# A change to a kernel

A Trainium2 kernel in Tile for eight cores. Each change is traced through the code before it is run; then its result is given, and at the end why.

## The inputs

From the reference program:

~~~python
kernel_name = 'mk_decoder_preln_d1_seqx_r4_855813'
~~~

The reference program's inputs, by name, type and shape, before any split over the cores:

~~~text
x: bfloat16 [8, 112, 512]
ctx_512: bfloat16 [8, 375, 128]
L0_attn_Wq: bfloat16 [512, 512]
L0_attn_bq: bfloat16 [512]
L0_attn_Wk: bfloat16 [512, 512]
L0_attn_bk: bfloat16 [512]
L0_attn_Wv: bfloat16 [512, 512]
L0_attn_bv: bfloat16 [512]
L0_attn_Wo: bfloat16 [512, 512]
L0_attn_bo: bfloat16 [512]
L0_xattn_Wq: bfloat16 [512, 512]
L0_xattn_Wkv_expand: bfloat16 [1024, 128]
L0_xattn_Wout: bfloat16 [512, 512]
L0_ffn_w_gating: bfloat16 [2, 512, 2048]
L0_ffn_w_linear: bfloat16 [2048, 512]
~~~

## The kernel

This version passes the check below.

~~~python
import numpy as np
import ml_dtypes
from concourse import mybir
from concourse.libnrt import PhysicalAddress, get_dma_mask_from_physical, logical_to_physical_core_id
from concourse.kernels.custom_comms.operand import DstId, remote_transfer
A = mybir.AluOpType
F = mybir.ActivationFunctionType
BF = mybir.dt.bfloat16
F32 = mybir.dt.float32
F16 = mybir.dt.float16
I16 = mybir.dt.int16
ET = mybir.EngineType
T = 112
E = 512
SC = 1.0 / float(np.sqrt(32.0))
ALL = ("core_a", "core_b", "hbm")
def input_shard_spec():
    return {
        "x": (ALL, None, None),
        "ctx_512": (ALL, None, None),
        "L0_xattn_Wq": (("core_a", "core_b"), "hbm"),
        "L0_xattn_Wout": (("core_a", "core_b"), "hbm"),
        "L0_xattn_Wkv_expand": (ALL, None),
        "L0_ffn_w_gating": (None, None, ALL),
        "L0_ffn_w_linear": (ALL, None),
    }
def _consts():
    p = np.arange(128)
    bf = ml_dtypes.bfloat16
    eye = np.eye(128, dtype=np.float32)
    perm = np.zeros((128, 128), np.float16)
    perm[p, p ^ 1] = 1.0
    pos = np.arange(T, dtype=np.float32)[None, :]
    theta = np.power(np.float32(10000.0), -(((p % 32) // 2) * 2).astype(np.float32) / 32)[:, None]
    cos = np.cos(pos * theta).astype(np.float16)
    sin = (np.sin(pos * theta) * np.where(p % 2 == 0, 1.0, -1.0)[:, None]).astype(np.float16)
    q = p[:, None]
    k = np.arange(T)[None, :]
    m = np.where(k > q, -1e30, 0.0).astype(bf)
    mt = np.where(q > k, -1e30, 0.0).astype(bf)
    a = np.concatenate([eye.astype(np.float16).view(np.int16), eye.astype(bf).view(np.int16)], axis=1)
    b = np.concatenate([x.view(np.int16) for x in (perm, cos, sin)], axis=1)
    d = np.concatenate([x.view(np.int16) for x in ((-eye).astype(bf), m, mt)], axis=1)
    return [np.ascontiguousarray(t) for t in (a, b, d, eye)]
def kernel(tc, ins, outs):
    nc = tc.nc
    V, S, P, PE, SY = nc.vector, nc.scalar, nc.gpsimd, nc.tensor, nc.sync
    out = outs[0]
    tabs = _consts()
    ca_d, cb_d, cd_d, ce_d = [nc.inline_tensor(t, name=f"ctab_{i}") for i, t in enumerate(tabs)]
    with tc.sbuf_pool(name="sb", bufs=1) as sb, tc.psum_pool(name="ps", bufs=1) as psp:
        def bank(i, shape, dt=F32):
            return psp.tile(shape, dt, tag=f"b{i}", name=f"b{i}", bufs=1)
        xin = sb.tile([T, E], BF, name="xin")
        ca = sb.tile([128, tabs[0].shape[1]], I16, name="ca")
        cbt = sb.tile([128, tabs[1].shape[1]], I16, name="cbt")
        cdt = sb.tile([128, tabs[2].shape[1]], I16, name="cdt")
        i32 = sb.tile([128, 128], F32, name="i32")
        wq = sb.tile([128, 4, E], BF, name="wq")
        wk = sb.tile([128, 4, E], BF, name="wk")
        wv = [sb.tile([128, 2, E], BF, name=f"wv{i}") for i in range(2)]
        wo = sb.tile([128, 4, E], BF, name="wo")
        brow = sb.tile([128, E], BF, name="brow")
        sel = sb.tile([128, 4, T], F16, name="sel")
        ctx = sb.tile([T, 128], BF, name="ctx")
        xw_in = sb.tile([128, 5, 128], BF, name="xw_in")
        xw_raw = sb.tile([128, 5, 128], BF, name="xw_raw")
        g_raw = sb.tile([128, 2, 4, 256], BF, name="g_raw")
        l_raw = sb.tile([128, 2, E], BF, name="l_raw")
        g_q = [sb.tile([128, 2, 4, 128], BF, name=f"g_q{h}") for h in range(2)]
        l_q = [sb.tile([128, E], BF, name=f"l_q{h}") for h in range(2)]
        xw = sb.tile([128, 8, 5, 128], BF, name="xw")
        gw = [sb.tile([128, 8, 2, 4, 128], BF, name=f"gw{h}") for h in range(2)]
        lw = [sb.tile([128, 8, E], BF, name=f"lw{h}") for h in range(2)]
        fin = [sb.tile([T, 8, 256], BF, name=f"fin{i}") for i in range(2)]
        fo = [sb.tile([T, 256], BF, name=f"fo{i}") for i in range(2)]
        wz = sb.tile([128, E], F16, name="wz")
        mhalf = sb.tile([128, 1], F32, name="mhalf")
        scr = sb.tile([1, 1], F32, name="scr")
        v1 = sb.tile([T, 16, 33], F16, name="v1")
        v2 = sb.tile([T, 16, 33], F16, name="v2")
        ident, identb = ca[:, 0:128].bitcast(F16), ca[:, 128:256].bitcast(BF)
        perm = cbt[:, 0:128].bitcast(F16)
        cos, sin = cbt[:, 128:240].bitcast(F16), cbt[:, 240:352].bitcast(F16)
        negi = cdt[:, 0:128].bitcast(BF)
        mask, maskt = cdt[:, 128:240].bitcast(BF), cdt[:, 240:352].bitcast(BF)
        hs = [slice(0, 256), slice(256, 512)]
        def warm(b, n, cols=E):
            t = bank(b, [128, E])
            for _ in range(n):
                PE.matmul(t[:, 0:cols], lhsT=wz[:, 0:128], rhs=wz[:, 0:cols], start=True, stop=True)
        def ln_stats(srcs):
            n = len(srcs)
            st = sb.tile([T, n, V.BN_STATS_DIM], F32, name="st", bufs=3)
            mv = sb.tile([T, 2], F32, name="mv", bufs=3)
            ve = sb.tile([T, 1], F32, name="ve", bufs=3)
            rstd = sb.tile([T, 1], F32, name="rstd", bufs=3)
            for i, x in enumerate(srcs):
                V.bn_stats(out=st[:, i], in_=x)
            V.bn_aggr(out=mv[:], in_=st[:])
            V.tensor_scalar(out=ve[:], in0=mv[:, 1:2], scalar1=1e-5, scalar2=None, op0=A.add)
            P.tensor_tensor(out=rstd[:], in0=ve[:], in1=mhalf[0:T], op=A.pow)
            return mv[:, 0:1], rstd[:, 0:1]
        def center(xr, mean, name):
            xc = [sb.tile([T, 256], F16, name=f"{name}{i}") for i in range(2)]
            V.tensor_scalar(out=xc[0][:], in0=xr[0][:], scalar1=mean, scalar2=None, op0=A.subtract)
            S.activation(out=xc[1][:], in_=xr[1][:], func=F.Identity, bias=mean, scale=-1.0)
            return xc
        def transpose_signed(xc, dst, b0, b1):
            for i, b in enumerate((b0, b1)):
                tp = bank(b, [128, 2, T])
                for c in range(2):
                    PE.matmul(tp[:, c, :], lhsT=xc[i][:, c * 128:(c + 1) * 128], rhs=(identb, negi)[i][0:T, 0:T], start=True, stop=True)
                (V.tensor_copy if i == 0 else S.copy)(out=dst[:, 2 * i:2 * i + 2, :], in_=tp[:])
        def row_bcast(rstd, b):
            rb = bank(b, [128, T])
            PE.matmul(rb[:], lhsT=rstd.to_broadcast([T, 128]), rhs=i32[0:T, 0:T], start=True, stop=True)
            rbs = sb.tile([128, T], F32, name="rbs")
            S.copy(out=rbs[:], in_=rb[:])
            return rbs
        def transpose4(src, dst, b0, b1):
            for i, b in enumerate((b0, b1)):
                tp = bank(b, [128, 2, T], F16)
                for c in range(2):
                    cc_ = 2 * i + c
                    PE.transpose(tp[:, c, :], src[:, cc_ * 128:(cc_ + 1) * 128], ident[0:T, 0:T])
                (V.tensor_copy if i == 0 else S.copy)(out=dst[:, 2 * i:2 * i + 2, :], in_=tp[:])
        def qa(src, t1):
            V.tensor_scalar(out=t1.bitcast(I16), in0=src.bitcast(I16), scalar1=0x7F80, scalar2=0x0040, op0=A.bitwise_and, op1=A.bitwise_or)
            V.tensor_scalar(out=t1, in0=t1, scalar1=1.5 * 2 ** -6, scalar2=16.0, op0=A.max, op1=A.mult)
        def open_bank(b, m):
            t = bank(b, [T, 4, T])
            PE.matmul(t[:], lhsT=identb[0:T, 0:T], rhs=m[0:T].unsqueeze(1).to_broadcast([T, 4, T]), start=True, stop=False)
            return t
        def attend(sg, qt, kt, vt, pfx, tb, pb, ob, split, hooks):
            for c in range(4):
                for j in range(4):
                    PE.matmul(sg[j][:, c, :], lhsT=qt[32 * j:32 * j + 32, c, :], rhs=kt[32 * j:32 * j + 32, c, :], start=False, stop=(c == 3))
            nm = sb.tile([T, 16], BF, name="nm" + pfx)
            pt = sb.tile([T, 4, 4, T], F16, name="pt" + pfx)
            o = sb.tile([T, 4, 4, 32], F16, name="o" + pfx)
            tg = [None] * 4
            po = [None] * 2
            def open_t(js):
                for j in js:
                    tg[j] = open_bank(tb[j], maskt)
                for c in range(4):
                    for j in js:
                        PE.matmul(tg[j][:, c, :], lhsT=kt[32 * j:32 * j + 32, c, :], rhs=qt[32 * j:32 * j + 32, c, :], start=False, stop=False)
            def close_t(j):
                for c in range(4):
                    i = 4 * j + c
                    PE.matmul(tg[j][:, c, :], lhsT=nm[:, i:i + 1].to_broadcast([T, T]), rhs=negi[0:T, 0:T], start=False, stop=(c == 3))
                S.activation(out=pt[:, j], in_=tg[j][:], func=F.Exp, scale=SC)
            def pv(j):
                for c in range(4):
                    PE.matmul(po[j // 2][:, j % 2, c, :], lhsT=pt[:, j, c, :], rhs=vt[:, 4 * c + j, :], start=True, stop=True)
            def norm(half):
                rec = sb.tile([T, 2, 4], F32, name="rec" + pfx, bufs=2)
                V.reciprocal(out=rec[:], in_=po[half][:, :, :, 32])
                V.tensor_tensor(out=o[:, :, 2 * half:2 * half + 2, :].rearrange("p c j d -> p j c d"), in0=po[half][:, :, :, 0:32], in1=rec[:].unsqueeze(3).to_broadcast([T, 2, 4, 32]), op=A.mult)
            open_t(range(split))
            for j in range(4):
                V.tensor_reduce(out=nm[:, 4 * j:4 * j + 4], in_=sg[j][:], axis=mybir.AxisListType.X, op=A.max)
            hooks[0]()
            close_t(0)
            close_t(1)
            open_t(range(split, 4))
            close_t(2)
            close_t(3)
            for half in range(2):
                po[half] = bank(pb[half], [T, 2, 4, 33])
                pv(2 * half)
                pv(2 * half + 1)
                hooks[1 + half]()
                norm(half)
            hooks[3]()
            ot = sb.tile([128, 4, T], F16, name="ot" + pfx)
            transpose4(o[:].rearrange("p a b c -> p (a b c)"), ot, ob[0], ob[1])
            hooks[4]()
            return ot
        def w4(k):
            return ins[k][:, :].rearrange("(c p) e -> p c e", p=128)
        V.memset(brow[:], 0.0)
        V.memset(wz[:], 0.0)
        V.memset(mhalf[:], -0.5)
        P.memset(sel[:], 0.0)
        for i in range(4):
            P.memset(sel[32 * i:32 * i + 1, i, :], 1.0)
        V.memset(v1[:, :, 32:33], 1.0)
        V.memset(v2[:, :, 32:33], 1.0)
        P.memset(fin[0][:], 0.0)
        V.memset(fin[1][:], 0.0)
        def bias_load(i):
            S.dma_start(out=brow[32 * i:32 * i + 1, :], in_=ins["L0_attn_" + ("bq", "bk", "bv", "bo")[i]][None, :])
        S.dma_start(out=wq[:], in_=w4("L0_attn_Wq"))
        bias_load(0)
        bias_load(1)
        S.activation(out=scr[:], in_=mhalf[0:1], func=F.Exp)
        bias_load(2)
        bias_load(3)
        SY.dma_start(out=xin[:], in_=ins["x"][0])
        SY.dma_start(out=ca[:], in_=ca_d[:, :])
        SY.dma_start(out=wk[:], in_=w4("L0_attn_Wk"))
        SY.dma_start(out=cbt[:], in_=cb_d[:, :])
        SY.dma_start(out=xw_raw[:, 0:2, :], in_=ins["L0_xattn_Wq"][:, :].rearrange("o (c i) -> o c i", c=2))
        SY.dma_start(out=xw_raw[:, 2:4, :], in_=ins["L0_xattn_Wout"][:, :].rearrange("o (c i) -> o c i", c=2))
        SY.dma_start(out=xw_raw[:, 4, :], in_=ins["L0_xattn_Wkv_expand"][:, :])
        SY.dma_start(out=wv[0][:], in_=w4("L0_attn_Wv")[:, 0:2])
        SY.dma_start(out=cdt[:], in_=cd_d[:, :])
        SY.dma_start(out=wv[1][:], in_=w4("L0_attn_Wv")[:, 2:4])
        G = ins["L0_ffn_w_gating"]
        for i in range(2):
            SY.dma_start(out=g_raw[:, i], in_=G[i].rearrange("(c p) h -> p c h", p=128))
        SY.dma_start(out=l_raw[:], in_=ins["L0_ffn_w_linear"][:, :].rearrange("(h p) e -> p h e", p=128))
        SY.dma_start(out=ctx[:], in_=ins["ctx_512"][0, 0:T, :])
        SY.dma_start(out=wo[:], in_=w4("L0_attn_Wo"))
        SY.dma_start(out=i32[:], in_=ce_d[:, :])
        with tc.collective(replica_groups=[list(range(8))], shared_outs=[xw[:], gw[0][:], gw[1][:], lw[0][:], lw[1][:], fin[0][:], fin[1][:]], sems=7) as cc, \
                tc.manual_schedule(engines={ET.PE, ET.DVE, ET.Activation, ET.Pool}):
            rs = cc.sems
            t1s = {}
            def piece(k):
                if k[0] == "g":
                    _, h, i = k
                    return g_raw[:, i, :, h * 128:(h + 1) * 128], g_q[h][:, i]
                h = k[1]
                return l_raw[:, h].rearrange("p (a b) -> p a b", a=4), l_q[h][:].rearrange("p (a b) -> p a b", a=4)
            def wqa(*k):
                t1s[k] = sb.tile([128, 4, 128], BF, name="wq1", bufs=4)
                qa(piece(k)[0], t1s[k][:])
            def wqb(eng, *k):
                t2 = sb.tile([128, 4, 128], BF, name="wq2", bufs=4)
                src, dst = piece(k)
                eng.tensor_tensor(out=t2[:], in0=t1s[k][:], in1=src, op=A.add)
                eng.tensor_tensor(out=dst, in0=t2[:], in1=t1s[k][:], op=A.subtract)
            def send_g(h):
                cc.remote_dma_broadcast_einops(gw[h][:], g_q[h][:], remote_sem=rs[1 + h], repeat="R p a b c -> S p R a b c")
            def send_l(h):
                cc.remote_dma_broadcast_einops(lw[h][:], l_q[h][:], remote_sem=rs[3 + h], repeat="R p a -> S p R a")
            warm(5, 8)
            mean, rstd = ln_stats([xin[:]])
            xn = sb.tile([T, E], F16, name="xn1")
            V.tensor_scalar(out=xn[:], in0=xin[:], scalar1=mean, scalar2=rstd, op0=A.subtract, op1=A.mult)
            xt = sb.tile([128, 4, T], F16, name="xt1")
            transpose4(xn, xt, 0, 1)
            pqk = []
            for w, bi in ((wq, 0), (wk, 1)):
                pq = bank(2 + bi, [128, 4, T])
                for m in range(4):
                    PE.matmul(pq[:, m, :], lhsT=brow[:, m * 128:(m + 1) * 128], rhs=sel[:, bi, :], start=True, stop=False)
                    for c in range(4):
                        PE.matmul(pq[:, m, :], lhsT=w[:, c, m * 128:(m + 1) * 128], rhs=xt[:, c, :], start=False, stop=(c == 3))
                pqk.append(pq)
            cosb, sinb = [t.unsqueeze(1).to_broadcast([128, 4, T]) for t in (cos, sin)]
            m1 = [sb.tile([128, 4, T], F16, name=f"m1{i}") for i in range(2)]
            m2 = [sb.tile([128, 4, T], F16, name=f"m2{i}") for i in range(2)]
            qr = [sb.tile([128, 4, T], F16, name=f"qr{i}") for i in range(2)]
            ks = sb.tile([128, 4, T], F16, name="ks")
            V.tensor_tensor(out=m2[0][:], in0=pqk[0][:], in1=sinb, op=A.mult)
            V.tensor_tensor(out=m1[0][:], in0=pqk[0][:], in1=cosb, op=A.mult)
            S.copy(out=ks[:], in_=pqk[1][:])
            V.tensor_tensor(out=m2[1][:], in0=ks[:], in1=sinb, op=A.mult)
            V.tensor_tensor(out=m1[1][:], in0=ks[:], in1=cosb, op=A.mult)
            tw = bank(4, [128, 5, 128], BF)
            for i in range(5):
                PE.transpose(tw[:, i, :], xw_raw[:, i, :], identb)
            prq = bank("B", [128, 4, T])
            PE.matmul(prq[:], lhsT=perm, rhs=m2[0][:], start=True, stop=False)
            PE.matmul(prq[:], lhsT=ident, rhs=m1[0][:], start=False, stop=True)
            S.copy(out=qr[0][:], in_=prq[:])
            S.copy(out=xw_in[:], in_=tw[:])
            pvv = bank("A", [T, E])
            def vmm(lhsT, rhs, start, stop):
                PE.matmul(pvv[:], lhsT=lhsT, rhs=rhs, start=start, stop=stop)
            vmm(sel[:, 2, :], brow[:], True, False)
            for c in range(2):
                vmm(xt[:, c, :], wv[0][:, c, :], False, False)
            prk = [bank(5, [128, 2, T]), bank(0, [128, 2, T])]
            for op, mm, st in ((perm, m2[1], True), (ident, m1[1], False)):
                for i in range(2):
                    PE.matmul(prk[i][:], lhsT=op, rhs=mm[:, 2 * i:2 * i + 2], start=st, stop=not st)
            V.tensor_copy(out=qr[1][:, 0:2], in_=prk[0][:])
            S.copy(out=qr[1][:, 2:4], in_=prk[1][:])
            sg = [open_bank(b, mask) for b in (1, 2, 3, "B")]
            for c in range(2):
                vmm(xt[:, 2 + c, :], wv[1][:, c, :], False, c == 1)
            S.copy(out=v1[:, :, 0:32], in_=pvv[:].rearrange("p (a b) -> p a b", a=16))
            cc.remote_dma_broadcast_einops(xw[:], xw_in[:], remote_sem=rs[0], repeat="R p a b -> S p R a b")
            xr = []
            def h1():
                wqa("g", 0, 0)
                wqb(P, "g", 0, 0)
            def h3():
                wqa("g", 0, 1)
                xr.extend([bank("A", [T, 256]), bank("B", [T, 256])])
                for i in range(2):
                    PE.matmul(xr[i][:], lhsT=identb[0:T, 0:T], rhs=xin[:, hs[i]], start=True, stop=False, skip_group_check=True)
                    PE.matmul(xr[i][:], lhsT=sel[:, 3, :], rhs=brow[:, hs[i]], start=False, stop=False, skip_group_check=True)
                warm(0, 2)
            def h4():
                wqb(V, "g", 0, 1)
                send_g(0)
            no = lambda: None
            ot = attend(sg, qr[0], qr[1], v1, "a", (4, 5, 0, 1), (2, 3), (4, 5), 3, (no, h1, no, h3, h4))
            for i in range(2):
                for c in range(4):
                    PE.matmul(xr[i][:], lhsT=ot[:, c, :], rhs=wo[:, c, hs[i]], start=False, stop=(c == 3), skip_group_check=True)
            mean, rstd = ln_stats([xr[0][:], xr[1][:]])
            tcx = bank(0, [128, T], BF)
            PE.transpose(tcx[:], ctx[:], identb[0:T, 0:T])
            ctxt = sb.tile([128, T], BF, name="ctxt")
            S.copy(out=ctxt[:], in_=tcx[:])
            sg = [open_bank(b, mask) for b in (1, 2)]
            warm(3, 3)
            xc = center(xr, mean, "xc2")
            xt2 = sb.tile([128, 4, T], F16, name="xt2")
            transpose_signed(xc, xt2, 3, 4)
            rbs = row_bcast(rstd, 5)
            wqa("g", 1, 0)
            wqb(P, "g", 1, 0)
            wqa("g", 1, 1)
            wqb(P, "g", 1, 1)
            cc.wait_inc(rs[0], 16, acquire=[xw[:]])
            pk = bank(0, [128, 4, T])
            for m in range(4):
                PE.matmul(pk[:, m, :], lhsT=xw[:, m, 4, :], rhs=ctxt[:], start=True, stop=True)
            k2 = sb.tile([128, 4, T], F16, name="k2")
            S.copy(out=k2[:], in_=pk[:])
            q2 = sb.tile([128, 4, T], F16, name="q2")
            for i in range(2):
                pq = bank(3 + i, [128, 2, T])
                for mm in range(2):
                    m = 2 * i + mm
                    for c in range(4):
                        PE.matmul(pq[:, mm, :], lhsT=xw[:, 2 * m + c // 2, c % 2, :], rhs=xt2[:, c, :], start=(c == 0), stop=(c == 3))
                V.tensor_tensor(out=q2[:, 2 * i:2 * i + 2], in0=pq[:], in1=rbs[:].unsqueeze(1).to_broadcast([128, 2, T]), op=A.mult)
            pv2 = bank(5, [T, 4, 128])
            PE.matmul(pv2[:], lhsT=ctxt[:], rhs=xw[:, 4:8, 4, :], start=True, stop=True)
            S.copy(out=v2[:, :, 0:32], in_=pv2[:].rearrange("p a (b c) -> p (a b) c", b=4))
            sg += [open_bank(b, mask) for b in (0, 5)]
            def g1():
                wqa("l", 0)
                wqb(P, "l", 0)
                send_g(1)
                send_l(0)
            def g3():
                wqa("l", 1)
                warm(1, 2)
            def g4():
                wqb(V, "l", 1)
                send_l(1)
            ot2 = attend(sg, q2, k2, v2, "b", (3, 4, 1, 2), (0, 5), (3, 4), 2, (no, g1, no, g3, g4))
            S.activation(out=scr[:], in_=mhalf[0:1], func=F.Gelu_apprx_tanh)
            xwo = xw[:].rearrange("p (m two) a b -> p m two a b", two=2)
            for i in range(2):
                for c in range(4):
                    PE.matmul(xr[i][:].rearrange("p (a b) -> p a b", a=2), lhsT=ot2[:, c, :], rhs=xwo[:, 2 * i:2 * i + 2, c // 2, 2 + c % 2, :], start=False, stop=(c == 3), skip_group_check=True)
            mean, rstd = ln_stats([xr[0][:], xr[1][:]])
            warm(2, 7)
            xc = center(xr, mean, "xc3")
            u1 = [sb.tile([T, 256], F16, name=f"u1{i}") for i in range(2)]
            u2 = [sb.tile([T, 256], F16, name=f"u2{i}") for i in range(2)]
            xq = [sb.tile([T, 256], F16, name=f"xq{i}") for i in range(2)]
            for i in range(2):
                V.tensor_scalar(out=xc[i][:], in0=xc[i][:], scalar1=rstd, scalar2=None, op0=A.mult)
            for i in range(2):
                V.tensor_scalar(out=u1[i][:].bitcast(I16), in0=xc[i][:].bitcast(I16), scalar1=0x7C00, scalar2=None, op0=A.bitwise_and)
            for i in range(2):
                V.tensor_scalar(out=u1[i][:], in0=u1[i][:], scalar1=2.0 ** -6, scalar2=1.5 * 2 ** 7, op0=A.max, op1=A.mult)
            for i in range(2):
                V.tensor_tensor(out=u2[i][:], in0=u1[i][:], in1=xc[i][:], op=A.add)
            for i in range(2):
                V.tensor_tensor(out=xq[i][:], in0=u2[i][:], in1=u1[i][:], op=A.subtract)
            warm(3, 4)
            xt3 = sb.tile([128, 4, T], F16, name="xt3")
            transpose_signed(xq, xt3, 0, 1)
            for h in range(2):
                cc.wait_inc(rs[1 + h], 16, acquire=[gw[h][:]])
            for h in range(2):
                cc.wait_inc(rs[3 + h], 16, acquire=[lw[h][:]])
            grp = [(0, 0, 4), (0, 4, 4), (1, 0, 4), (1, 4, 2), (1, 6, 2)]
            gb = [(2, 3), (4, 5), (0, 1), (2, 3), (4, 5)]
            aqs = []
            def lin(n, i):
                h, a0, na = grp[n]
                for a in range(na):
                    PE.matmul(xr[i][:], lhsT=aqs[n][:, a, :], rhs=lw[h][:, a0 + a, hs[i]], start=False, stop=(n == 4 and a == na - 1), skip_group_check=True)
            for n, (h, a0, na) in enumerate(grp):
                pg, pf = [bank(b, [128, na, T]) for b in gb[n]]
                for i, pp in ((0, pg), (1, pf)):
                    for a in range(na):
                        for c in range(4):
                            PE.matmul(pp[:, a, :], lhsT=gw[h][:, a0 + a, i, c, :], rhs=xt3[:, c, :], start=(c == 0), stop=(c == 3))
                gl, ac, t1, t2 = [sb.tile([128, na, T], BF, name=f"{nm}{na}", bufs=2) for nm in ("gl", "ac", "fa", "fb")]
                aq = sb.tile([128, na, T], BF, name=f"aq{n}")
                S.activation(out=gl[:], in_=pg[:], func=F.Gelu_apprx_tanh)
                if n < 3:
                    fb = sb.tile([128, na, T], BF, name="ff", bufs=2)
                    S.copy(out=fb[:], in_=pf[:])
                    V.tensor_tensor(out=ac[:], in0=fb[:], in1=gl[:], op=A.mult)
                else:
                    V.tensor_tensor(out=ac[:], in0=pf[:], in1=gl[:], op=A.mult)
                qa(ac[:], t1[:])
                V.tensor_tensor(out=t2[:], in0=t1[:], in1=ac[:], op=A.add)
                (P if n < 2 else V).tensor_tensor(out=aq[:], in0=t2[:], in1=t1[:], op=A.subtract)
                aqs.append(aq)
                if n == 3:
                    lin(0, 0)
                    lin(0, 1)
            lin(1, 0)
            lin(1, 1)
            for n in (2, 3, 4):
                lin(n, 0)
            V.tensor_copy(out=fo[0][:], in_=xr[0][:])
            for n in (2, 3, 4):
                lin(n, 1)
            S.copy(out=fo[1][:], in_=xr[1][:])
            for arm in tc.SwitchCoreId([ET.Pool], n=256):
                rank = arm.logical % 8
                me = arm.pa.phys
                node = [logical_to_physical_core_id(lg, arm.node_id_4, trn_type="TRN2") for lg in range(128)]
                first = arm.logical % 128 - rank
                dst = node[first]
                pa = PhysicalAddress.from_phys(dst)
                total = sum(bin(get_dma_mask_from_physical(node[first + r], dst)).count("1") for r in range(8))
                for i in range(2):
                    cc.remote_dma_fused([remote_transfer(
                        dst_ids=[DstId(rid=pa.rid, pnc=pa.pnc)], dma_engine_mask=get_dma_mask_from_physical(me, dst),
                        remote_sem=rs[5 + i].sem, src=fo[i][:], dst=fin[i][:, rank, :])])
                if rank == 0:
                    for i in range(2):
                        cc.wait_inc(rs[5 + i], total, acquire=[fin[i][:]])
        for i in range(2):
            (SY, S)[i].dma_start(out=out[:, :, hs[i]].rearrange("b t e -> t b e"), in_=fin[i][:])
~~~

## The check

Each version is built for the chip and then run in the instruction-level simulator with its race detector on. The run must end, and the outputs must be finite and agree with the reference within bounds. A version can fail by a data race, a semaphore race, a deadlock, NaN or inf, wrong values, a read of memory that it has not written, or a refusal by the build. The simulator fills memory that was never written with NaN and refuses most reads of bytes that still belong to an earlier tile. Tile gives a tile its slot at its first write; tiles of one tag take their slots in the order in which the code first writes them, while other ready work may be reordered; a deadlock over slots is found when the kernel is built.

## Change 1, to the kernel above

~~~diff
--- before.py
+++ after.py
@@ -60,8 +60,8 @@
         wk = sb.tile([128, 4, E], BF, name="wk")
         wv = [sb.tile([128, 2, E], BF, name=f"wv{i}") for i in range(2)]
         wo = sb.tile([128, 4, E], BF, name="wo")
-        brow = sb.tile([128, E], BF, name="brow")
-        sel = sb.tile([128, 4, T], F16, name="sel")
+        brow = [sb.tile([128, E], BF, name=f"brow{i}") for i in range(2)]
+        sel = sb.tile([128, 2, T], F16, name="sel")
         ctx = sb.tile([T, 128], BF, name="ctx")
         xw_in = sb.tile([128, 5, 128], BF, name="xw_in")
         xw_raw = sb.tile([128, 5, 128], BF, name="xw_raw")
@@ -132,21 +132,26 @@
             t = bank(b, [T, 4, T])
             PE.matmul(t[:], lhsT=identb[0:T, 0:T], rhs=m[0:T].unsqueeze(1).to_broadcast([T, 4, T]), start=True, stop=False)
             return t
-        def attend(sg, qt, kt, vt, pfx, tb, pb, ob, split, hooks):
-            for c in range(4):
-                for j in range(4):
-                    PE.matmul(sg[j][:, c, :], lhsT=qt[32 * j:32 * j + 32, c, :], rhs=kt[32 * j:32 * j + 32, c, :], start=False, stop=(c == 3))
+        def attend(sg, qt, kt, vt, pfx, tb, pb, ob, hooks):
             nm = sb.tile([T, 16], BF, name="nm" + pfx)
             pt = sb.tile([T, 4, 4, T], F16, name="pt" + pfx)
             o = sb.tile([T, 4, 4, 32], F16, name="o" + pfx)
             tg = [None] * 4
             po = [None] * 2
+            def mm_s(js):
+                for c in range(4):
+                    for j in js:
+                        PE.matmul(sg[j][:, c, :], lhsT=qt[32 * j:32 * j + 32, c, :], rhs=kt[32 * j:32 * j + 32, c, :], start=False, stop=(c == 3))
+            def mm_t(js):
+                for c in range(4):
+                    for j in js:
+                        PE.matmul(tg[j][:, c, :], lhsT=kt[32 * j:32 * j + 32, c, :], rhs=qt[32 * j:32 * j + 32, c, :], start=False, stop=False)
             def open_t(js):
                 for j in js:
                     tg[j] = open_bank(tb[j], maskt)
-                for c in range(4):
-                    for j in js:
-                        PE.matmul(tg[j][:, c, :], lhsT=kt[32 * j:32 * j + 32, c, :], rhs=qt[32 * j:32 * j + 32, c, :], start=False, stop=False)
+            def maxes(js):
+                for j in js:
+                    V.tensor_reduce(out=nm[:, 4 * j:4 * j + 4], in_=sg[j][:], axis=mybir.AxisListType.X, op=A.max)
             def close_t(j):
                 for c in range(4):
                     i = 4 * j + c
@@ -159,15 +164,7 @@
                 rec = sb.tile([T, 2, 4], F32, name="rec" + pfx, bufs=2)
                 V.reciprocal(out=rec[:], in_=po[half][:, :, :, 32])
                 V.tensor_tensor(out=o[:, :, 2 * half:2 * half + 2, :].rearrange("p c j d -> p j c d"), in0=po[half][:, :, :, 0:32], in1=rec[:].unsqueeze(3).to_broadcast([T, 2, 4, 32]), op=A.mult)
-            open_t(range(split))
-            for j in range(4):
-                V.tensor_reduce(out=nm[:, 4 * j:4 * j + 4], in_=sg[j][:], axis=mybir.AxisListType.X, op=A.max)
-            hooks[0]()
-            close_t(0)
-            close_t(1)
-            open_t(range(split, 4))
-            close_t(2)
-            close_t(3)
+            hooks[0](mm_s, mm_t, open_t, close_t, maxes)
             for half in range(2):
                 po[half] = bank(pb[half], [T, 2, 4, 33])
                 pv(2 * half)
@@ -181,26 +178,25 @@
             return ot
         def w4(k):
             return ins[k][:, :].rearrange("(c p) e -> p c e", p=128)
-        V.memset(brow[:], 0.0)
         V.memset(wz[:], 0.0)
+        V.memset(brow[0][:], 0.0)
         V.memset(mhalf[:], -0.5)
+        V.memset(brow[1][:], 0.0)
         P.memset(sel[:], 0.0)
-        for i in range(4):
+        for i in range(2):
             P.memset(sel[32 * i:32 * i + 1, i, :], 1.0)
         V.memset(v1[:, :, 32:33], 1.0)
         V.memset(v2[:, :, 32:33], 1.0)
         P.memset(fin[0][:], 0.0)
         V.memset(fin[1][:], 0.0)
-        def bias_load(i):
-            S.dma_start(out=brow[32 * i:32 * i + 1, :], in_=ins["L0_attn_" + ("bq", "bk", "bv", "bo")[i]][None, :])
-        S.dma_start(out=wq[:], in_=w4("L0_attn_Wq"))
-        bias_load(0)
-        bias_load(1)
+        def bias_load(eng, i):
+            eng.dma_start(out=brow[i // 2][32 * (i % 2):32 * (i % 2) + 1, :], in_=ins["L0_attn_" + ("bq", "bk", "bv", "bo")[i]][None, :])
+        SY.dma_start(out=xin[:], in_=ins["x"][0])
+        SY.dma_start(out=wq[:], in_=w4("L0_attn_Wq"))
+        bias_load(S, 0)
+        SY.dma_start(out=ca[:], in_=ca_d[:, :])
+        bias_load(S, 1)
         S.activation(out=scr[:], in_=mhalf[0:1], func=F.Exp)
-        bias_load(2)
-        bias_load(3)
-        SY.dma_start(out=xin[:], in_=ins["x"][0])
-        SY.dma_start(out=ca[:], in_=ca_d[:, :])
         SY.dma_start(out=wk[:], in_=w4("L0_attn_Wk"))
         SY.dma_start(out=cbt[:], in_=cb_d[:, :])
         SY.dma_start(out=xw_raw[:, 0:2, :], in_=ins["L0_xattn_Wq"][:, :].rearrange("o (c i) -> o c i", c=2))
@@ -208,14 +204,14 @@
         SY.dma_start(out=xw_raw[:, 4, :], in_=ins["L0_xattn_Wkv_expand"][:, :])
         SY.dma_start(out=wv[0][:], in_=w4("L0_attn_Wv")[:, 0:2])
         SY.dma_start(out=cdt[:], in_=cd_d[:, :])
+        bias_load(SY, 2)
+        bias_load(SY, 3)
         SY.dma_start(out=wv[1][:], in_=w4("L0_attn_Wv")[:, 2:4])
         G = ins["L0_ffn_w_gating"]
         for i in range(2):
             SY.dma_start(out=g_raw[:, i], in_=G[i].rearrange("(c p) h -> p c h", p=128))
-        SY.dma_start(out=l_raw[:], in_=ins["L0_ffn_w_linear"][:, :].rearrange("(h p) e -> p h e", p=128))
+        SY.dma_start(out=wo[:], in_=w4("L0_attn_Wo"))
         SY.dma_start(out=ctx[:], in_=ins["ctx_512"][0, 0:T, :])
-        SY.dma_start(out=wo[:], in_=w4("L0_attn_Wo"))
-        SY.dma_start(out=i32[:], in_=ce_d[:, :])
         with tc.collective(replica_groups=[list(range(8))], shared_outs=[xw[:], gw[0][:], gw[1][:], lw[0][:], lw[1][:], fin[0][:], fin[1][:]], sems=7) as cc, \
                 tc.manual_schedule(engines={ET.PE, ET.DVE, ET.Activation, ET.Pool}):
             rs = cc.sems
@@ -248,7 +244,7 @@
             for w, bi in ((wq, 0), (wk, 1)):
                 pq = bank(2 + bi, [128, 4, T])
                 for m in range(4):
-                    PE.matmul(pq[:, m, :], lhsT=brow[:, m * 128:(m + 1) * 128], rhs=sel[:, bi, :], start=True, stop=False)
+                    PE.matmul(pq[:, m, :], lhsT=brow[0][:, m * 128:(m + 1) * 128], rhs=sel[:, bi, :], start=True, stop=False)
                     for c in range(4):
                         PE.matmul(pq[:, m, :], lhsT=w[:, c, m * 128:(m + 1) * 128], rhs=xt[:, c, :], start=False, stop=(c == 3))
                 pqk.append(pq)
@@ -273,36 +269,52 @@
             pvv = bank("A", [T, E])
             def vmm(lhsT, rhs, start, stop):
                 PE.matmul(pvv[:], lhsT=lhsT, rhs=rhs, start=start, stop=stop)
-            vmm(sel[:, 2, :], brow[:], True, False)
             for c in range(2):
-                vmm(xt[:, c, :], wv[0][:, c, :], False, False)
-            prk = [bank(5, [128, 2, T]), bank(0, [128, 2, T])]
+                vmm(xt[:, c, :], wv[0][:, c, :], c == 0, False)
+            sg = [open_bank(b, mask) for b in (0, 1, 5)]
+            prk = [bank(2 + i, [128, 2, T]) for i in range(2)]
             for op, mm, st in ((perm, m2[1], True), (ident, m1[1], False)):
                 for i in range(2):
                     PE.matmul(prk[i][:], lhsT=op, rhs=mm[:, 2 * i:2 * i + 2], start=st, stop=not st)
             V.tensor_copy(out=qr[1][:, 0:2], in_=prk[0][:])
             S.copy(out=qr[1][:, 2:4], in_=prk[1][:])
-            sg = [open_bank(b, mask) for b in (1, 2, 3, "B")]
-            for c in range(2):
-                vmm(xt[:, 2 + c, :], wv[1][:, c, :], False, c == 1)
-            S.copy(out=v1[:, :, 0:32], in_=pvv[:].rearrange("p (a b) -> p a b", a=16))
+            sg.append(open_bank("B", mask))
+            S.dma_start(out=l_raw[:], in_=ins["L0_ffn_w_linear"][:, :].rearrange("(h p) e -> p h e", p=128))
+            S.dma_start(out=i32[:], in_=ce_d[:, :])
             cc.remote_dma_broadcast_einops(xw[:], xw_in[:], remote_sem=rs[0], repeat="R p a b -> S p R a b")
             xr = []
+            def h0(mm_s, mm_t, open_t, close_t, maxes):
+                open_t([0])
+                mm_s(range(4))
+                mm_t([0])
+                maxes(range(4))
+                for c in range(2):
+                    vmm(xt[:, 2 + c, :], wv[1][:, c, :], False, False)
+                vmm(sel[:, 0, :], brow[1][:], False, True)
+                S.copy(out=v1[:, :, 0:32], in_=pvv[:].rearrange("p (a b) -> p a b", a=16))
+                open_t([1, 2])
+                close_t(0)
+                mm_t([1, 2])
+                close_t(1)
+                open_t([3])
+                mm_t([3])
+                close_t(2)
+                close_t(3)
             def h1():
                 wqa("g", 0, 0)
                 wqb(P, "g", 0, 0)
-            def h3():
-                wqa("g", 0, 1)
                 xr.extend([bank("A", [T, 256]), bank("B", [T, 256])])
                 for i in range(2):
                     PE.matmul(xr[i][:], lhsT=identb[0:T, 0:T], rhs=xin[:, hs[i]], start=True, stop=False, skip_group_check=True)
-                    PE.matmul(xr[i][:], lhsT=sel[:, 3, :], rhs=brow[:, hs[i]], start=False, stop=False, skip_group_check=True)
+                    PE.matmul(xr[i][:], lhsT=sel[:, 1, :], rhs=brow[1][:, hs[i]], start=False, stop=False, skip_group_check=True)
+            def h3():
+                wqa("g", 0, 1)
                 warm(0, 2)
             def h4():
                 wqb(V, "g", 0, 1)
                 send_g(0)
             no = lambda: None
-            ot = attend(sg, qr[0], qr[1], v1, "a", (4, 5, 0, 1), (2, 3), (4, 5), 3, (no, h1, no, h3, h4))
+            ot = attend(sg, qr[0], qr[1], v1, "a", (4, 2, 3, 0), (1, 5), (2, 3), (h0, h1, no, h3, h4))
             for i in range(2):
                 for c in range(4):
                     PE.matmul(xr[i][:], lhsT=ot[:, c, :], rhs=wo[:, c, hs[i]], start=False, stop=(c == 3), skip_group_check=True)
@@ -312,21 +324,25 @@
             ctxt = sb.tile([128, T], BF, name="ctxt")
             S.copy(out=ctxt[:], in_=tcx[:])
             sg = [open_bank(b, mask) for b in (1, 2)]
-            warm(3, 3)
+            cc.wait_inc(rs[0], 16, acquire=[xw[:]])
+            pk = bank(0, [128, 4, T])
+            for m in range(4):
+                PE.matmul(pk[:, m, :], lhsT=xw[:, m, 4, :], rhs=ctxt[:], start=True, stop=True)
+            pv2 = bank(5, [T, 4, 128])
+            PE.matmul(pv2[:], lhsT=ctxt[:], rhs=xw[:, 4:8, 4, :], start=True, stop=True)
+            warm(3, 2)
             xc = center(xr, mean, "xc2")
+            k2 = sb.tile([128, 4, T], F16, name="k2")
+            S.copy(out=k2[:], in_=pk[:])
             xt2 = sb.tile([128, 4, T], F16, name="xt2")
             transpose_signed(xc, xt2, 3, 4)
-            rbs = row_bcast(rstd, 5)
+            rbs = row_bcast(rstd, 0)
+            S.copy(out=v2[:, :, 0:32], in_=pv2[:].rearrange("p a (b c) -> p (a b) c", b=4))
+            sg.append(open_bank(5, mask))
             wqa("g", 1, 0)
             wqb(P, "g", 1, 0)
             wqa("g", 1, 1)
             wqb(P, "g", 1, 1)
-            cc.wait_inc(rs[0], 16, acquire=[xw[:]])
-            pk = bank(0, [128, 4, T])
-            for m in range(4):
-                PE.matmul(pk[:, m, :], lhsT=xw[:, m, 4, :], rhs=ctxt[:], start=True, stop=True)
-            k2 = sb.tile([128, 4, T], F16, name="k2")
-            S.copy(out=k2[:], in_=pk[:])
             q2 = sb.tile([128, 4, T], F16, name="q2")
             for i in range(2):
                 pq = bank(3 + i, [128, 2, T])
@@ -335,10 +351,23 @@
                     for c in range(4):
                         PE.matmul(pq[:, mm, :], lhsT=xw[:, 2 * m + c // 2, c % 2, :], rhs=xt2[:, c, :], start=(c == 0), stop=(c == 3))
                 V.tensor_tensor(out=q2[:, 2 * i:2 * i + 2], in0=pq[:], in1=rbs[:].unsqueeze(1).to_broadcast([128, 2, T]), op=A.mult)
-            pv2 = bank(5, [T, 4, 128])
-            PE.matmul(pv2[:], lhsT=ctxt[:], rhs=xw[:, 4:8, 4, :], start=True, stop=True)
-            S.copy(out=v2[:, :, 0:32], in_=pv2[:].rearrange("p a (b c) -> p (a b) c", b=4))
-            sg += [open_bank(b, mask) for b in (0, 5)]
+            sg.append(open_bank(0, mask))
+            warm(3, 1)
+            def g0(mm_s, mm_t, open_t, close_t, maxes):
+                mm_s(range(4))
+                open_t([0])
+                mm_t([0])
+                maxes(range(4))
+                open_t([1])
+                close_t(0)
+                mm_t([1])
+                open_t([2])
+                close_t(1)
+                mm_t([2])
+                open_t([3])
+                mm_t([3])
+                close_t(2)
+                close_t(3)
             def g1():
                 wqa("l", 0)
                 wqb(P, "l", 0)
@@ -350,7 +379,7 @@
             def g4():
                 wqb(V, "l", 1)
                 send_l(1)
-            ot2 = attend(sg, q2, k2, v2, "b", (3, 4, 1, 2), (0, 5), (3, 4), 2, (no, g1, no, g3, g4))
+            ot2 = attend(sg, q2, k2, v2, "b", (3, 4, 1, 2), (0, 5), (3, 4), (g0, g1, no, g3, g4))
             S.activation(out=scr[:], in_=mhalf[0:1], func=F.Gelu_apprx_tanh)
             xwo = xw[:].rearrange("p (m two) a b -> p m two a b", two=2)
             for i in range(2):
@@ -362,8 +391,8 @@
             u1 = [sb.tile([T, 256], F16, name=f"u1{i}") for i in range(2)]
             u2 = [sb.tile([T, 256], F16, name=f"u2{i}") for i in range(2)]
             xq = [sb.tile([T, 256], F16, name=f"xq{i}") for i in range(2)]
-            for i in range(2):
-                V.tensor_scalar(out=xc[i][:], in0=xc[i][:], scalar1=rstd, scalar2=None, op0=A.mult)
+            V.tensor_scalar(out=xc[0][:], in0=xc[0][:], scalar1=rstd, scalar2=None, op0=A.mult)
+            S.activation(out=xc[1][:], in_=xc[1][:], func=F.Copy, scale=rstd)
             for i in range(2):
                 V.tensor_scalar(out=u1[i][:].bitcast(I16), in0=xc[i][:].bitcast(I16), scalar1=0x7C00, scalar2=None, op0=A.bitwise_and)
             for i in range(2):
@@ -386,7 +415,9 @@
                 h, a0, na = grp[n]
                 for a in range(na):
                     PE.matmul(xr[i][:], lhsT=aqs[n][:, a, :], rhs=lw[h][:, a0 + a, hs[i]], start=False, stop=(n == 4 and a == na - 1), skip_group_check=True)
-            for n, (h, a0, na) in enumerate(grp):
+            acts = []
+            def gate(n):
+                h, a0, na = grp[n]
                 pg, pf = [bank(b, [128, na, T]) for b in gb[n]]
                 for i, pp in ((0, pg), (1, pf)):
                     for a in range(na):
@@ -395,23 +426,49 @@
                 gl, ac, t1, t2 = [sb.tile([128, na, T], BF, name=f"{nm}{na}", bufs=2) for nm in ("gl", "ac", "fa", "fb")]
                 aq = sb.tile([128, na, T], BF, name=f"aq{n}")
                 S.activation(out=gl[:], in_=pg[:], func=F.Gelu_apprx_tanh)
+                ff = pf
                 if n < 3:
-                    fb = sb.tile([128, na, T], BF, name="ff", bufs=2)
-                    S.copy(out=fb[:], in_=pf[:])
-                    V.tensor_tensor(out=ac[:], in0=fb[:], in1=gl[:], op=A.mult)
-                else:
-                    V.tensor_tensor(out=ac[:], in0=pf[:], in1=gl[:], op=A.mult)
-                qa(ac[:], t1[:])
+                    ff = sb.tile([128, na, T], BF, name="ff", bufs=2)
+                    S.copy(out=ff[:], in_=pf[:])
+                acts.append((ff, gl, ac, t1, t2))
+                aqs.append(aq)
+            def act_mul(n):
+                ff, gl, ac, t1, t2 = acts[n]
+                V.tensor_tensor(out=ac[:], in0=ff[:], in1=gl[:], op=A.mult)
+            def act_and(n):
+                ff, gl, ac, t1, t2 = acts[n]
+                V.tensor_scalar(out=t1[:].bitcast(I16), in0=ac[:].bitcast(I16), scalar1=0x7F80, scalar2=0x0040, op0=A.bitwise_and, op1=A.bitwise_or)
+            def act_max(n):
+                t1 = acts[n][3]
+                V.tensor_scalar(out=t1[:], in0=t1[:], scalar1=1.5 * 2 ** -6, scalar2=16.0, op0=A.max, op1=A.mult)
+            def act_add(n):
+                ff, gl, ac, t1, t2 = acts[n]
                 V.tensor_tensor(out=t2[:], in0=t1[:], in1=ac[:], op=A.add)
-                (P if n < 2 else V).tensor_tensor(out=aq[:], in0=t2[:], in1=t1[:], op=A.subtract)
-                aqs.append(aq)
+            def act_sub(eng, n):
+                ff, gl, ac, t1, t2 = acts[n]
+                eng.tensor_tensor(out=aqs[n][:], in0=t2[:], in1=t1[:], op=A.subtract)
+            for n in range(5):
+                gate(n)
                 if n == 3:
                     lin(0, 0)
-                    lin(0, 1)
-            lin(1, 0)
-            lin(1, 1)
-            for n in (2, 3, 4):
-                lin(n, 0)
+            for n in range(3):
+                act_mul(n)
+                act_and(n)
+                act_max(n)
+                act_add(n)
+                act_sub(P, n)
+            act_mul(3)
+            act_and(3)
+            act_max(3)
+            act_mul(4)
+            act_add(3)
+            act_and(4)
+            act_sub(V, 3)
+            act_max(4)
+            act_add(4)
+            act_sub(V, 4)
+            for n, i in ((1, 0), (0, 1), (1, 1), (2, 0), (3, 0), (4, 0)):
+                lin(n, i)
             V.tensor_copy(out=fo[0][:], in_=xr[0][:])
             for n in (2, 3, 4):
                 lin(n, 1)
~~~

### Trace

1. The diff in order.
   - `brow` becomes two [128, E] BF tiles; `sel` shrinks to [128, 2, T].
   - `attend` loses `split`. Its score, transposed-score and max code becomes `mm_s`, `mm_t`, `open_t`, `maxes`, driven by `hooks[0]`.
   - Memsets and loads are reordered. `bias_load` takes an engine. `l_raw` and `i32` move to the Activation queue.
   - First attention: the `pvv` bias matmul goes last. `sg` takes banks 0, 1, 5, B; `prk` 2, 3; `tb` (4, 2, 3, 0); `pb` (1, 5); `ob` (2, 3). `xr` opens in `h1`.
   - Second attention: `wait_inc(rs[0], 16)`, `pk` and `pv2` come earlier. `rbs` uses bank 0; `sg` takes 1, 2, 5, 0.
   - One `xc[1]` scaling moves to Activation with `F.Copy, scale=rstd`.
   - The FFN loop is split into `gate`, `act_*` and reordered `lin` calls, over tags `gl4`, `ac4`, `fa4`, `fb4`, `ff` and tiles `aq0`..`aq4`.

2. Do the bias rows still match the selectors? `brow[i // 2][32 * (i % 2)...]` puts bq at tile 0 row 0, bk at tile 0 row 32, bv at tile 1 row 0, bo at tile 1 row 32. `sel[32 * i:32 * i + 1, i, :]` is one at row 0 for index 0 and at row 32 for index 1. The q and k loop uses `brow[0]` with `bi` 0 and 1. The `vmm` uses `sel[:, 0, :]` with `brow[1]`, giving bv; `xr` uses `sel[:, 1, :]` with `brow[1]`, giving bo. Both tiles are fully memset before the row DMAs. All four agree.

3. Does `pvv` still accumulate correctly? Its first matmul has `start` true (`c == 0`), the next three false, and the bias matmul closes with stop true. Bank A holds nothing else meanwhile, so the zero-region rule of the Trainium skill's PSUM page, a start clearing the whole bank's bits, does no harm. The `v1` copy follows the stop, and `pv` reads `v1` later.

4. Can the first attention's bank order block? Banks 0 and 1 held the `xt1` transposes, copied out before the q/k matmuls could run. Bank 5 held `warm`. `prk` in 2 and 3 follows the reads of `pqk`. Bank B follows the copy to `qr[0]`. In `h0`, `tg[0]` takes bank 4 after the `xw_in` copy; `tg[1]`, `tg[2]` take 2 and 3 after the `qr[1]` copies; `tg[3]` takes 0 after the max over `sg[0]`. `po` takes 1 and 5 after the maxes over `sg[1]` and `sg[2]`. `xr` takes A after the `v1` copy and B after the max over `sg[3]`. No release stands behind its waiter on the same queue.

5. Can row tiles collide in one bank? `mm_s` runs j = 0..3 into four separate banks; `mm_t([1, 2])` uses banks 2 and 3. Each `sg` or `tg` tile sees one 32-row tile plus the full-height opener (and, for `tg`, the closer) that overlap its rows; a bank taken twice has the read of its first holder between, the max over an `sg` tile, as in bank 0 by `sg[0]` and then `tg[3]`, or the Exp over a `tg` tile. Closed by the separate banks and, where a bank is reused, by that read.

6. Does the earlier wait in the second attention block a peer? The `xw` send precedes every core's `wait_inc(rs[0], 16, ...)` and reads only `xw_in`, which is local. The `pk` and `pv2` reads of `xw` come after the wait. Bank 0 goes `tcx`, `pk`, `rb`, `sg[3]`, `po[0]`, with the copies to `ctxt`, `k2`, `rbs` and the max between. Bank 5 goes `pv2`, `sg[2]`, `po[1]`. The rest fall as `tg` on 3, 4, 1, 2, after `warm`, the second q product and two maxes. No cycle.

7. Are the moved loads and the Activation scaling in order? `i32` is written whole by its DMA before `row_bcast` names it; `l_raw` before `wqa("l", 0)`. The skill's ScalarE page gives a scale as a [128,1] pointer operand; `rstd` is [T, 1] in F32. The in-place `xc[1]` write precedes the `u1` reads. These stand.

8. FFN slots: `gl4` has 2 buffers and three users, n = 0, 1, 2. The gelu of n = 2 waits for `act_mul(0)` on Vector, which needs only the gelu and copy of n = 0, earlier on Activation. `ff` behaves the same. `fa4` and `fb4` for n = 2 wait for `act_sub(P, 0)` on Pool, which needs `act_add(0)`. Banks 2, 3 for n = 3 and 4, 5 for n = 4 free after Activation's reads for n = 0 and 1. No cycle here.

9. Who writes `aq0` before its first read? The new loop is `for n in range(5): gate(n)` with `if n == 3: lin(0, 0)`. At n = 0, `gate(0)` creates `aq0` and runs `aqs.append(aq)`; it emits the gate matmuls, the gelu and the `ff` copy, and no write to `aq0`. Trips 1 and 2 write nothing to it either. At n = 3, `lin(0, 0)` emits four matmuls with `lhsT=aqs[0][:, a, :]`, a = 0..3.
   The only writer is `act_sub(P, 0)`, `eng.tensor_tensor(out=aqs[n][:], ...)`, in the following loop `for n in range(3)`. Hence in the traced code the four reads precede the first write.

10. Could dependency tracking turn the later write into a producer? Dependencies come from the access history in code order: at `lin(0, 0)` that history holds no write to `aq0`, so no wait on Pool arises. The later subtract is instead ordered after the read. Engine independence does not help, since the required edge runs the other way. In the version before, the subtract of n = 0 was emitted inside trip 0, ahead of `lin(0, 0)` in trip 3; the split removed that order. `aq0` has a tag of its own with one tile, so no predecessor supplies valid bytes.

11. The remaining `lin` calls come after all `act_sub` calls, so `aq1`..`aq4` and the second-half read of `aq0` are written first. `stop` stays on n = 4, a = 1 for each half.

12. The one fault is certain on every schedule: `lin(0, 0)` reads `aq0` with no write before it. If the tile gets memory, the bytes are never written, and the check reports such a read before NaN could reach an output. A refusal by the build over a tile with no writer is the lesser possibility, as is a slot that never arrives. The forecast is a read of unwritten memory.

Verdict before the run: it reads memory that it has not written, or goes out of bounds (chance of passing: 3 in 100).

### Result

The version read memory that it had not written, or went out of bounds.

~~~text
concourse.bass_interp.WorkerFailure: Worker process crashed during simulation: 7 (exit code 1)
Worker 7 raised RuntimeError: Attempt to read data for sbuf tensor aq0_728 (id: 107) accessed memory that's uninitialized
~~~

## Trying a fix

Step 9 found this fault. The message's sbuf tensor `aq0_728` (id: 107) is the tile `aq0` read by `lin(0, 0)`, as worker 7 reports. The repair must emit `act_sub(P, 0)` before it; in-loop chains supply that and leave each engine's queue order as the change set it.

~~~diff
--- before.py
+++ after.py
@@ -450,12 +450,12 @@
             for n in range(5):
                 gate(n)
+                if n < 3:
+                    act_mul(n)
+                    act_and(n)
+                    act_max(n)
+                    act_add(n)
+                    act_sub(P, n)
                 if n == 3:
                     lin(0, 0)
-            for n in range(3):
-                act_mul(n)
-                act_and(n)
-                act_max(n)
-                act_add(n)
-                act_sub(P, n)
             act_mul(3)
             act_and(3)
~~~

Trips 0 to 2 now write `aq0` to `aq2` before trip 3 reads `aq0`, so the read waits for Pool. The third users of `gl4`, `ff`, `fa4` and `fb4` also follow the uses of the first. Pool's subtract needs nothing from `lin(0, 0)`, so no cycle arises. The remaining risk is a race or wrong value that the early crash hid; it weighs little. Chance of passing: 90 in 100.

The patched version passed the check.

The run confirms that writing `aq0` before `lin(0, 0)` closes the fault, and the check found no second one behind it; it was not run on a chip. The patch cures the fault. Each engine's queue keeps the order that the change gave it, so no part of the change is lost. Placing `lin(0, 0)` after the `for n in range(3)` loop would also mend it, but would put those matmuls behind `gate(4)` on the tensor queue.

## Why change 1 failed

The rule comes from how Tile tracks access history: of the writes to a tile, a read depends only on those traced before it, and a write traced later is ordered behind the read. Before the change each trip of the FFN loop emitted its own subtract into `aq` ahead of `aqs.append(aq)`, so any tile that `lin` could name already had its write.

On a chip (not run) the matmuls would take whatever SBUF held as their stationary operand and add it into `xr[0]`, with no ordering behind `aq0`'s producer; wrong values are likely, so the harm is real.

The trace in hindsight. The deciding step is 9; step 10 gives the missing edge correctly. The result settles step 12's doubt between a build refusal, a slot that never arrives and an unwritten read: the program was built and the simulator refused the read. Step 12 is wrong to say that the bytes are never written and to speak of a tile with no writer: `act_sub(P, 0)` does write `aq0`, but only behind the read, as step 10 has it.

Step 6 asks whether the earlier wait can block a peer. The call only declares the count and holds no engine; the `xw` reads themselves wait through `acquire=[xw[:]]`. The 16 is right: eight senders adding 2. The conclusion of step 6 stands.

To carry over. When a Tile loop is split so that a tile's creation and its write fall in different loops, check that each read of the tile, in whichever loop it stands, is still emitted after the write.
